# A change to a kernel

A Trainium2 kernel in raw Bass. Each change is traced through the code before it is run; then its result is given, and at the end why.

## The inputs

The reference program's inputs, by name, type and shape:

~~~text
x: float32 [12500, 64]
src: int32 [212500]
dst: int32 [212500]
edge_attr_64: float32 [212500, 64]
edge_type_8: int32 [212500]
L0_gnn_W1: float32 [64, 128]
L0_gnn_b1: float32 [128]
L0_gnn_gamma: float32 [128]
L0_gnn_bn_beta: float32 [128]
L0_gnn_W2: float32 [128, 64]
L0_gnn_b2: float32 [64]
L0_gnn_scale: float32 [1]
L1_gnn_W: float32 [64, 128]
L1_gnn_b: float32 [64]
L2_gnn_W: float32 [64, 64]
L2_gnn_c: float32 [1]
L3_gnn_conv_weights: float32 [8, 4, 64, 16]
L3_gnn_attn_l: float32 [8, 4, 16]
L3_gnn_attn_r: float32 [8, 4, 16]
L3_gnn_h_bias: float32 [64]
~~~

## The kernel

This version passes the check below. Parts that the changes do not touch are left out, as marked.

~~~python
from contextlib import ExitStack
import concourse.bass as bass
from concourse import mybir
F32 = mybir.dt.float32
BF16 = mybir.dt.bfloat16
I32 = mybir.dt.int32
ALU = mybir.AluOpType
ACT = mybir.ActivationFunctionType
AX = mybir.AxisListType.X
N, E, D, H = 12500, 212500, 64, 128
RELS, HEADS, DH = 8, 4, 16
P = 128
NP, NB = 125, 100
TILES = 4
W = P * TILES
SLOTS = 4
CHUNKS = SLOTS * -(-E // (SLOTS * W))
EP = CHUNKS * W
# ... lines 19 to 28 left out
ACC2 = D + 1
BLOCKS = -(-N // P)
BT = 8
RUN_BITS = 4
RUN = 1 << RUN_BITS
PARTS = 8
PC = PER // PARTS
NK = -(-(P * PC + BLOCKS * (RUN - 1)) // (P * RUN))
SORTED = NK * RUN
NT = 16 * -(-(E + PARTS * BLOCKS * (RUN - 1) + BLOCKS * (P - RUN)) // (P * 16))
# ... lines 39 to 41 left out
PERIOD = 23
# ... lines 43 to 46 left out
HOT = STREAMS * BLOCKS
HALVES = 2
STEPS = CHUNKS // HALVES
HALF = STEPS * W
REL_HEADS = RELS * HEADS
IDX_PIECES = 4
BLOCK_PIECES = 4
# ... lines 54 to 56 left out
EPS2 = 1e-15
def build(nc, x, src, dst, edge_attr, edge_type, w0a, b0a, gamma, beta, w0b, b0b, scale0,
          w1, b1, w2, c2, w3, al3, ar3, b3, out):
    with ExitStack() as whole:
# ... lines 61 to 68 left out
        run_g = dram("run_g", ((NT + 1) * P, ACC2), F32)
        acc_g = dram("acc_g", (BLOCKS * P, ACC2), F32)
        upto_d = dram("upto_d", (BLOCKS * P + 1,), F32)
        same = dram("same", (EP,), BF16)
        part = dram("part", (EP,), BF16)
# ... lines 74 to 84 left out
        def sb(name, shape, dt, ctx=whole):
            return ctx.enter_context(nc.sbuf_tensor(name, shape, dt))
        def counter(names, ctx):
            return [nc.alloc_semaphore(name=n) for n in names.split()]
# ... lines 89 to 97 left out
        X = sb("X", [NP, NB, D], F32)
        Hn = sb("Hn", [NP, NB, D], F32)
        T = sb("T", [NP, NB, D], F32)
# ... lines 101 to 105 left out
        final_q = sb("final_q", [BLOCKS, BLOCK_PIECES], I32)
# ... lines 107 to 115 left out
        def bcs(a, at, width=D):
            return a[:, :, None].broadcast_to([NP, at.stop - at.start, width])
# ... lines 118 to 129 left out
        def load_indices(sp, rows, sems, pieces=range(IDX_PIECES)):
# ... lines 131 to 139 left out
            def step(ins):
                count[0] += 1
                ins.then_inc(sem, 1)
                eng.wait_ge(sem, count[0])
            return step
        def layernorm_std(act, small, eps5, var_ready, std_ready, k=1, at=slice(0, NB)):
            act.wait_ge(var_ready, k)
            nc.scalar.activation(small[:, 1, at], small[:, 1, at], ACT.Sqrt, bias=eps5, scale=1.0 / D).then_inc(std_ready, 1)
        def layernorm_relu(dve, step, small, xin, hout, var_ready, std_ready, k=1, at=slice(0, NB)):
            v = nc.vector
            m, r, xa, ha, ta = small[:, 0, at], small[:, 1, at], xin[:, at, :], hout[:, at, :], T[:, at, :]
            step(v.reduce_sum(m, xa, AX))
            step(v.scalar_tensor_tensor(ha, bcs(m, at), -1.0 / D, xa, ALU.mult, ALU.add))
            step(v.tensor_tensor(ta, ha, ha, ALU.mult))
            step(v.reduce_sum(r, ta, AX))
            dve.sem_inc(var_ready, 1)
            dve.wait_ge(std_ready, k)
            step(v.reciprocal(r, r))
            step(v.scalar_tensor_tensor(ha, ha, 0.0, bcs(r, at), ALU.max, ALU.mult))
# ... lines 159 to 173 left out
        with nc.cleanup_on_exit(), ExitStack() as ctx:
# ... lines 175 to 195 left out
            QB = NB // 4
            LN_ACT = 10
            stats = sb("stats", [NP, 2, QB, 6], F32, ctx)
# ... lines 199 to 205 left out
            def quarter(q):
                return slice(q * QB, (q + 1) * QB)
# ... lines 208 to 393 left out
        def slot_free(eng, sem, c, each=1, ago=2):
            if not (isinstance(c, int) and c < ago):
                eng.wait_ge(sem, c * each + (1 - ago) * each)
# ... lines 397 to 403 left out
        def softmax_edges(layer):
            rel = layer == 3
            GW = D + HEADS if rel else D
            AHEAD = 0 if rel else 3
            SCORES = 2
            with nc.cleanup_on_exit(), ExitStack() as ctx:
                def psum(name, shape):
                    return ctx.enter_context(nc.psum_tensor(f"{name}_{layer}", shape, F32))
                def buf(name, shape, dt=F32):
                    return sb(f"{name}_{layer}", shape, dt, ctx)
                def sem(name):
                    return nc.alloc_semaphore(name=f"{name}_{layer}")
# ... lines 416 to 816 left out
        def mean_edges():
            with nc.cleanup_on_exit(), ExitStack() as ctx:
                def buf(name, shape, dt=F32):
                    return sb(f"m_{name}", shape, dt, ctx)
                def psum(name, shape):
                    return ctx.enter_context(nc.psum_tensor(f"m_{name}", shape, F32))
                def sem(name):
                    return nc.alloc_semaphore(name=f"m_{name}")
# ... lines 825 to 872 left out
                with nc.Block() as block:
# ... lines 874 to 972 left out
                    def _(dve):
# ... lines 974 to 992 left out
                            def step(ins):
                                count[0] += 1
                                ins.then_inc(split, 1)
                                dve.wait_ge(split, g * 5 + count[0])
# ... lines 997 to 1003 left out
                        def sort(p, w):
# ... lines 1005 to 1011 left out
                            if g >= 0:
                                buffer_free(dve, g, w)
                                n0, n1 = cum(w), cum(w + 1)
# ... lines 1015 to 1027 left out
                        v.tensor_tensor(X[:, :, :], X[:, :, :], b_row[:, None, :].broadcast_to([NP, NB, D]), ALU.add).then_inc(biased, 1)
# ... lines 1029 to 1032 left out
        def hyperbolic_edges(c_col, inv_sqrt_c):
            with nc.cleanup_on_exit(), ExitStack() as ctx:
                def buf(name, shape, dt=F32):
                    return sb(f"h_{name}", shape, dt, ctx)
                def psum(name, shape):
                    return ctx.enter_context(nc.psum_tensor(f"h_{name}", shape, F32))
                def sem(name):
                    return nc.alloc_semaphore(name=f"h_{name}")
# ... lines 1041 to 1047 left out
                near = buf("near", [P, SLOTS, BT, D + 1])
                rows_d = buf("rows_d", [P, SLOTS, BT, ROW2])
                hot = buf("hot", [P, SLOTS, BT, P])
                hot_t = buf("hot_t", [P, 2, BT * P])
                diff = buf("diff", [P, BT, D])
                dist = buf("dist", [P, BT])
                prod = buf("prod", [P, BT])
# ... lines 1055 to 1063 stand in the diff
                got_near, got_rows, put = ([sem(f"{n}{b}") for b in range(SLOTS)] for n in ("got_near", "got_rows", "put"))
                upright, got_map, placed, spread, cleared, split, compared, turned, moved, expanded, apart, squared, spaced, rooted, bounded, \
                    weighed, messaged, multiplied, ran, u_step, c_turn, d_step, r_step, l_step, issue, issue_a, pe_turn, got_idx = (sem(n) for n in (
                        "upright got_map placed spread cleared split compared turned moved expanded apart squared spaced rooted bounded "
                        "weighed messaged multiplied ran u_step c_turn d_step r_step l_step issue issue_a pe_turn got_idx").split())
                HB = BT // 2
# ... lines 1070 to 1073 left out
                with nc.Block() as block:
                    @block.sync
                    def _(sp):
                        sp.dma_start(block_s[:, :], block_g.rearrange("(a n) -> a n", a=1)).then_inc(got_map, 16)
                        sp.dma_start(goes_on[:, :], goes_g.rearrange("(a n) -> a n", a=1).broadcast_to([P, NT])).then_inc(got_map, 16)
                        sp.wait_ge(got_map, 32)
                        def load_blocks(c, b, r):
# ... lines 1081 to 1084 left out
                            for k, at in enumerate(blocks):
                                sp.dma_start(near[:, b, k, :], table2[bass.ds(at * P, P), 0:D + 1]).then_inc(got_near[b], 16)
# ... lines 1087 to 1091 left out
                    def _(pool):
                        pool.iota(place[:, :], pattern=[[1, P]], base=1, channel_multiplier=0,
                                  allow_small_or_imprecise_dtypes=True).then_inc(placed, 1)
                        for c in range(CHB):
# ... lines 1096 to 1099 left out
                            for k in range(BT):
                                pool.indirect_dma_start(
                                    out=rows_d[:, b, k, :], out_offset=None, in_=table2,
                                    in_offset=bass.IndirectOffsetOnAxis(ap=idx_d[:, c * BT + k:c * BT + k + 1], axis=0)).then_inc(got_rows[b], 16)
                    @block.tensor
                    def _(pe):
                        for t in range(2):
                            if t:
                                pe.wait_ge(split, 1)
                            for q in range(8 * t, min(8 * t + 8, TALL)):
                                n = min(P, NT - q * P)
                                mm = nc.tensor.transpose(ps_hot[:, q % 8 // 4, q % 4 * P:q % 4 * P + n], recs[0:n, q, :], ident[0:n, 0:n])
                            mm.then_inc(upright, 1)
                        pe.wait_ge(split, 2)
                        def add_up(c, b, r):
# ... lines 1115 to 1117 left out
                            for k in range(BT):
                                mm = nc.tensor.matmul(ps_sum[:, k // HB, (k % HB) * ACC2:(k % HB + 1) * ACC2], hot[:, b, k, :],
                                                      rows_d[:, b, k, D + 1:ROW2], start=True, stop=True)
                            mm.then_inc(multiplied, 1)
                        def turn_hot(c, b, r):
# ... lines 1123 to 1125 left out
                            for k in range(BT):
                                mm = nc.tensor.transpose(ps_hot[:, k // HB, (k % HB) * P:(k % HB + 1) * P], hot[:, b, k, :], ident[:, :])
                            mm.then_inc(turned, 1)
                        def expand(c, b, r):
                            pe.wait_ge(got_near[b], r * 16 * BT + 16 * BT)
                            slot_free(pe, apart, c, ago=1)
                            pe.wait_ge(moved, c + 1)
                            pe.sem_inc(pe_turn, 1)
                            for k in range(BT):
                                mm = nc.tensor.matmul(ps_src[:, k // HB, (k % HB) * (D + 1):(k % HB + 1) * (D + 1)],
                                                      hot_t[:, b % 2, k * P:(k + 1) * P], near[:, b, k, :], start=True, stop=True)
                            mm.then_inc(expanded, 1)
                        steps(pe, CHB, (3, add_up), (1, expand), (0, turn_hot))
                    @block.scalar
                    def _(act):
                        a = nc.scalar
                        act.wait_ge(placed, 1)
                        a.activation(ps_place[:, :].rearrange("p (k n) -> p k n", n=P),
                                     place[:, None, :].broadcast_to([P, W // P, P]), ACT.Copy).then_inc(spread, 1)
# ... lines 1145 to 1147 left out
                        def root(c, b, r):
                            act.wait_ge(spaced, c + 1)
                            a.activation(ratio[:, b % 2, :], ratio[:, b % 2, :], ACT.Sqrt).then_inc(rooted, 1)
                        def move(c, b, r):
                            act.wait_ge(turned, c + 1)
                            slot_free(act, expanded, c)
                            a.activation(hot_t[:, b % 2, :].rearrange("p (t n) -> p t n", t=2), ps_hot[:, :, :], ACT.Copy).then_inc(moved, 1)
# ... lines 1155 to 1163 stand in the diff
                            act.dma_start(run_g[bass.ds(c * (P * BT), P * BT), :].rearrange("(k n) f -> n k f", k=BT),
                                          run[:, b, :, :]).then_inc(put[b], 16)
                        steps(act, CHB, (2, square), (2, root), (2, weigh), (0, move), (3, store))
                        for b in range(SLOTS):
                            act.wait_ge(put[b], 16 * len(range(b, CHB, SLOTS)))
                    @block.vector
                    def _(dve):
                        v = nc.vector
                        v.memset(run[:, SLOTS - 1, BT - 1, :], 0.0).then_inc(cleared, 1)
# ... lines 1173 to 1175 left out
                        def chain(sem, c, length):
                            count = [0]
                            def step(ins):
                                count[0] += 1
                                assert count[0] <= length
                                ins.then_inc(sem, 1)
                                dve.wait_ge(sem, c * length + count[0])
                            return step
                        for t in range(2):
# ... lines 1185 to 1189 left out
                            for h in range(2):
                                m = min(W, n - h * W)
                                ins = v.tensor_copy(rec_i[:, h * W:h * W + m], ps_hot[:, h, 0:m])
                            ins.then_inc(split, 1)
# ... lines 1194 to 1199 left out
                        def compare(c, b, r):
                            slot_free(dve, multiplied, c, ago=SLOTS)
                            dve.sem_inc(c_turn, 1)
                            for t in range(2):
                                ins = v.tensor_tensor(hot[:, b, t * HB:(t + 1) * HB, :], ps_place[:, :].rearrange("p (k n) -> p k n", n=P),
                                                      loc[:, bass.ds(c * BT + t * HB, HB)][:, :, None].broadcast_to([P, HB, P]), ALU.is_equal)
                            ins.then_inc(compared, 1)
                        def differ(c, b, r):
                            dve.wait_ge(expanded, c + 1)
                            dve.wait_ge(got_rows[b], r * 16 * BT + 16 * BT)
# ... lines 1210 to 1212 left out
                            v.tensor_tensor(by_halves(diff[:, :, :]), halves_of(ps_src, D + 1)[:, :, :, 0:D],
                                            by_halves(rows_d[:, b, :, :])[:, :, :, 0:D], ALU.subtract).then_inc(apart, 1)
                        def distances(c, b, r):
# ... lines 1216 to 1223 left out
                            v.tensor_tensor(ratio[:, b % 2, :], dist[:, :], prod[:, :], ALU.mult).then_inc(spaced, 1)
                        def ratios(c, b, r):
                            step = chain(r_step, c, 4)
                            q = ratio[:, b % 2, :]
                            dve.wait_ge(rooted, c + 1)
                            step(v.tensor_scalar(q, q, 1e-8, CLIP, ALU.max, ALU.min))
                            step(v.tensor_scalar(low[:, :], q, 1.0, None, ALU.add))
                            step(v.tensor_scalar(high[:, :], q, -1.0, 1.0, ALU.mult, ALU.add))
                            step(v.reciprocal(low[:, :], low[:, :]))
                            v.tensor_tensor(q, high[:, :], low[:, :], ALU.mult).then_inc(bounded, 1)
# ... lines 1234 to 1240 stand in the diff
                            for k in range(BT):
                                slot_free(dve, ran, c * BT + k if isinstance(c, int) else c * BT + k, ago=1)
                                before = run[:, b, k - 1, :] if k else run[:, (b - 1) % SLOTS, BT - 1, :]
                                v.scalar_tensor_tensor(run[:, b, k, :], before, goes_on[:, bass.ds(c * BT + k, 1)],
                                                       ps_sum[:, k // HB, (k % HB) * ACC2:(k % HB + 1) * ACC2], ALU.mult, ALU.add) \
                                    .then_inc(ran, 1)
                        steps(dve, CHB, (2, differ), (3, messages), (0, compare), (2, distances), (2, ratios), (3, runs))
        def scatter_runs(pool, sem):
            for g in range(PARTS):
                for k in range(NK):
                    pool.indirect_dma_start(out=perm, out_offset=bass.IndirectOffsetOnAxis(ap=dest[:, g, k:k + 1], axis=0),
                                            in_=in_runs[:, g, k * RUN:(k + 1) * RUN], in_offset=None).then_inc(sem, 16)
        def gather_last(pool, into, table, sems, ends):
            for b in range(NB):
                pool.indirect_dma_start(out=into[:, b, :], out_offset=None, in_=table,
                                        in_offset=bass.IndirectOffsetOnAxis(ap=last_edge[:, b:b + 1], axis=0)) \
                    .then_inc(sems[sum(b >= end for end in ends)], 16)
        GROUP = 4
# ... lines 1259 to 1264 stand in the diff
            return slice(q * FIFTH, (q + 1) * FIFTH)
        def fifths(lo, hi):
            return slice(lo * FIFTH, hi * FIFTH)
        EQUAL = tuple(range(FIFTH, NB + 1, FIFTH))
# ... lines 1269 to 1283 stand in the diff
                    self.ps_t = ctx.enter_context(nc.psum_tensor(f"{name}_ps_t", [K, 2, 512], F32))
                self.ps_y = ctx.enter_context(nc.psum_tensor(f"{name}_ps_y", [NP, 2, 2 if self.wide else 1, 512], F32))
# ... lines 1286 to 1325 stand in the diff
            return a.rearrange("(p a) -> p a", a=1)
        def spread_row(a, parts):
            return a.rearrange("(a n) -> a n", a=1).broadcast_to([parts, a.shape[0]])
        def finish_softmax():
            with nc.cleanup_on_exit(), ExitStack() as ctx:
# ... lines 1331 to 1333 left out
                G = big[0:NP, :].rearrange("p (b f) -> p b f", b=NB)
                Y = big[:, 0:N]
# ... lines 1336 to 1342 left out
                stats = sb("n0_stats", [NP, max(b - a for a, b in zip((0,) + UNEQUAL, UNEQUAL)), 6], F32, ctx)
                scale_c = sb("scale_c", [NP, 1], F32, ctx)
                eps_h = sb("eps_h", [H, 1], F32, ctx)
                ps_t = ctx.enter_context(nc.psum_tensor("n0_ps_t", [D, 2, 512], F32))
                ps_y = ctx.enter_context(nc.psum_tensor("n0_ps_y", [H, 2, 512], F32))
                ps_z = ctx.enter_context(nc.psum_tensor("n0_ps_z", [NP, 2, 512], F32))
                gathered = counter("n0_gathered0 n0_gathered1 n0_gathered2 n0_gathered3 n0_gathered4", ctx)
                got_w, ran, sq_ready, rooted, u_ready, turned, moved, hidden, biased, divided, var_done, \
                    squared, std_out, scaled, relued, z_ready, z_taken, var_ready, std_ready, normed, put, a_step = counter(
# ... lines 1352 to 1384 left out
                COLS = GROUP * NP
                def ring(g):
# ... lines 1387 to 1650 left out
        def atanh_over(dve, step, sem_in, sem_out, k, y, norm, s, out_f, at=slice(0, NB)):
# ... lines 1652 to 1670 left out
        def logarithms(act, sem_in, sem_out, k, s, at=slice(0, NB)):
# ... lines 1672 to 1674 left out
        def norms(dve, step, src_rows, out_n, sem_in, sem_out, k, at=slice(0, NB)):
            step(nc.vector.tensor_tensor(T[:, at, :], src_rows, src_rows, ALU.mult))
            step(nc.vector.reduce_sum(out_n, T[:, at, :], AX))
            dve.sem_inc(sem_in, 1)
            dve.wait_ge(sem_out, k)
# ... lines 1680 to 1685 left out
        def finish_mean():
            with nc.cleanup_on_exit(), ExitStack() as ctx:
                TURNS = 3
                RING = TURNS * FIFTH
                G = sb("G1", [NP, RING, 2 * D], F32, ctx)
# ... lines 1691 to 1719 left out
                with nc.Block() as block:
# ... lines 1721 to 1845 left out
                    def _(dve):
# ... lines 1847 to 1856 left out
                        def aggregate(q):
                            at, here = fifth(q), fifth(q % TURNS)
# ... lines 1859 to 1861 left out
                        def normalize(q):
                            at = fifth(q)
                            m, r, mid, dev = less_mean, s[:, 1, at], s[:, 0, at], by_std
                            mean_e, mean_o, m2_e, m2_o = stats[:, :, 1], stats[:, :, 4], stats[:, :, 2], stats[:, :, 5]
                            for j in range(FIFTH):
                                ins = v.bn_stats(stats[:, j, :], X[:, q * FIFTH + j, :])
# ... lines 1868 to 1879 left out
                        def table_of(h):
                            at, k = thirds[h], at_third[h]
                            q, g = table[:, at, 0:D], table[:, at, D + 2:ROW2]
                            f1, f2, t1, n1, k_ = s1[:, at], s2[:, at], tmp[:, at], tn[:, at], k1[:, at]
                            here = slice(0, at.stop - at.start)
# ... lines 1885 to 1892 left out
                            dve.sem_inc(ask_root, 1)
                            dve.wait_ge(root, 2 * k + 1)
# ... lines 1895 to 1909 left out
                            dve.sem_inc(ask_root, 1)
                            dve.wait_ge(root, 2 * k + 2)
                            clip_norm(step, nf[:, at], CLIP, f1, t1)
                            step(v.tensor_scalar(t1, nf[:, at], sc_, None, ALU.mult))
                            atanh_over(dve, step, ask_log, logged, 2 * h + 2, t1, nf[:, at], s, k_, at)
                            step(v.tensor_tensor(f1, f1, k_, ALU.mult))
                            step(v.tensor_scalar(by_log[:, here], f1, sc_, None, ALU.mult))
                            step(v.scalar_tensor_tensor(g, q, EPS2, bcs(by_log[:, here], at), ALU.add, ALU.mult))
                            dve.sem_inc(tabled, 1)
                        def lengths(n_squares, n_roots, out_n, at):
                            dve.wait_ge(squared, n_squares)
# ... lines 1921 to 1926 stand in the diff
                            if q == FIRST:
                                table_of(0)
                            lin1.take(dve, lambda g, y: v.tensor_tensor(
                                X[:, g * GROUP:(g + 1) * GROUP, :], X[:, g * GROUP:(g + 1) * GROUP, :],
                                y[:, 0, 0:GROUP * D].rearrange("p (b f) -> p b f", f=D), ALU.add), q * EACH, (q + 1) * EACH)
                            dve.wait_ge(lin1.taken, (q + 1) * EACH)
# ... lines 1933 to 1952 left out
        def finish_hyperbolic():
            with nc.cleanup_on_exit(), ExitStack() as ctx:
                acc = sb("acc_s", [NP, NB, ACC2], F32, ctx)
                w_p = sb("w3_all", [P, RELS, ROW3], F32, ctx)
# ... lines 1957 to 1962 left out
                dst_o = sb("dst_o", [P, NB, RELS, HEADS], F32, ctx)
                lin3 = Linear(ctx, "lin3", D, RELS * ROW3, tall=P)
                got_acc = counter("n2_got_acc0 n2_got_acc1 n2_got_acc2 n2_got_acc3", ctx)
                got_w, ran, var_ready, std_ready, ask_root, root, ask_tanh, tanhed, ask_exp, exped, h_ready, blank = counter(
                    "n2_got_w n2_ran n2_var_ready n2_std_ready n2_ask_root n2_root n2_ask_tanh n2_tanhed "
# ... lines 1968 to 1978 stand in the diff
                    def _(sp):
                        for r in range(RELS):
                            sp.dma_start(w_all[:, r, HEADS:HEADS + D].rearrange("p (h d) -> p h d", h=HEADS),
                                         w3[r].rearrange("h i d -> i h d")).then_inc(got_w, 16)
                        for t, a in ((al, al3), (ar, ar3)):
                            sp.dma_start(t[:, :], spread_row(a.rearrange("r h d -> (r h d)"), D)).then_inc(got_w, 16)
                        by_block = acc_g.rearrange("(b j n) f -> b j (n f)", b=BLOCKS, j=BLOCK_PIECES)
                        for j in range(BLOCK_PIECES):
                            sp.wait_ge(got_sums[j], 16)
                            for some in (slice(0, BLOCKS - BLOCKS % 16), slice(BLOCKS - BLOCKS % 16, BLOCKS)):
                                sp.dma_start(by_block[some, j, :], sums_b[some, j, :]).then_inc(kept, 16)
                        sp.wait_ge(kept, 32 * BLOCK_PIECES)
                        for q in range(QUARTERS):
                            for some in (slice(0, EVEN), slice(EVEN, NP)):
                                sp.dma_start(acc[some, quarter(q), :], nodes(acc_g[0:N, :])[some, quarter(q), :]).then_inc(got_acc[q], 16)
                        t3s = table3s.rearrange("(p b r) f -> p b (r f)", p=NP, b=NB)
                        for g in range(NB):
                            sp.wait_ge(copied, g + 1)
                            for some in (slice(0, EVEN), slice(EVEN, NP)):
                                sp.dma_start(t3s[some, g, :], rows_o[some, g % DEEP, :, :].rearrange("p r f -> p (r f)")).then_inc(put[g % DEEP], 16)
                        for b in range(DEEP):
# ... lines 2000 to 2014 stand in the diff
                            pool.indirect_dma_start(
                                out=at_first, out_offset=bass.IndirectOffsetOnAxis(ap=first_row[:, g:g + 1], axis=0),
                                in_=dst_o[:, g, :, :].rearrange("p r f -> p (r f)"), in_offset=None).then_inc(put_v, 16)
                        pool.wait_ge(put_v, 16 * NB)
                    @block.tensor
                    def _(pe):
# ... lines 2021 to 2027 stand in the diff
                        def power(q):
                            act.wait_ge(ask_exp, q + 1)
                            a.activation(T[:, quarter(q), :], T[:, quarter(q), :], ACT.Exp).then_inc(exped, 1)
                        def length(q):
                            act.wait_ge(ask_root, q + 1)
                            a.activation(zn[:, quarter(q)], zn[:, quarter(q)], ACT.Sqrt).then_inc(root, 1)
                        def bend(q):
                            act.wait_ge(ask_tanh, q + 1)
                            a.activation(th[:, quarter(q)], tmp[:, quarter(q)], ACT.Tanh).then_inc(tanhed, 1)
                        def deviation(q):
                            layernorm_std(act, s, eps5[:, :], var_ready, std_ready, q + 1, quarter(q))
                        def take(g):
                            act.wait_ge(lin3.multiplied, g + 1)
                            if g >= DEEP:
                                act.wait_ge(put[g % DEEP], 32 * (g // DEEP))
                            both = lin3.ps_y[:, g % 2, :, 0:RELS * ROW3 // 2].rearrange("p t (r f) -> p t r f", f=ROW3)
                            a.activation(rows_o[:, g % DEEP, :, :].rearrange("p (t r) f -> p t r f", t=2), both[:, :, :, 0:SRC3],
# ... lines 2045 to 2100 stand in the diff
                G_p = sb("G3", [P, NB, 2 * D], F32, ctx)
                G = G_p[0:NP, :, :]
                inverse = sb("inverse", [NP, FIFTH, HEADS], F32, ctx)
                factor = ctx.enter_context(nc.psum_tensor("n3_factor", [NP, FIFTH, HEADS], F32))
                gathered = counter("n3_gathered0 n3_gathered1 n3_gathered2 n3_gathered3 n3_gathered4", ctx)
                ran, done, put = counter("n3_ran n3_done n3_put", ctx)
                with nc.Block() as block:
                    @block.sync
                    def _(sp):
                        for q in range(FIFTHS):
                            sp.wait_ge(done, q + 1)
                            sp.dma_start(nodes(out)[:, fifth(q), :], X[:, fifth(q), :]).then_inc(put, 16)
# ... lines 2113 to 2119 left out
                    def _(dve):
                        v = nc.vector
                        step = stepper(dve, ran)
                        for q in range(FIFTHS):
                            at = fifth(q)
                            dve.wait_ge(gathered[q], 16 * FIFTH)
                            den, msg = G[:, at, 0:D:DH], G[:, at, D:2 * D]
# ... lines 2127 to 2163 left out
~~~

## The check

Each version is built for the chip and then run in the instruction-level simulator with its race detector on. The run must end, and the outputs must be finite and agree with the reference within bounds. A version can fail by a data race, a semaphore race, a deadlock, NaN or inf, wrong values, a read of memory that it has not written, or a refusal by the build. The simulator fills memory that was never written with NaN and refuses most reads of bytes that still belong to an earlier tile.

## Change 1, to the kernel above

~~~diff
--- before.py
+++ after.py
@@ -1055,9 +1055,9 @@
                 ratio = buf("ratio", [P, 2, BT])
                 low = buf("low", [P, BT])
                 high = buf("high", [P, BT])
-                weight = buf("weight", [P, 2, BT])
                 run = buf("run", [P, SLOTS, BT, ACC2])
                 ps_place = psum("ps_place", [P, W])
+                weight = psum("ps_weight", [P, W])[:, 0:BT]
                 ps_hot = psum("ps_hot", [P, 2, W])
                 ps_src = psum("ps_src", [P, 2, W])
                 ps_sum = psum("ps_sum", [P, 2, W])
@@ -1155,9 +1155,9 @@
                         def weigh(c, b, r):
                             act.wait_ge(bounded, c + 1)
                             a.activation(ratio[:, b % 2, :], ratio[:, b % 2, :], ACT.Ln).then_inc(l_step, 1)
-                            slot_free(act, messaged, c)
+                            slot_free(act, messaged, c, ago=1)
                             act.wait_ge(l_step, c + 1)
-                            a.activation(weight[:, b % 2, :], ratio[:, b % 2, :], ACT.Exp, scale=inv_sqrt_c[:, :]).then_inc(weighed, 1)
+                            a.activation(weight, ratio[:, b % 2, :], ACT.Exp, scale=inv_sqrt_c[:, :]).then_inc(weighed, 1)
                         def store(c, b, r):
                             act.wait_ge(ran, c * BT + BT)
                             act.sem_inc(issue_a, 1)
@@ -1234,7 +1234,7 @@
                         def messages(c, b, r):
                             dve.wait_ge(weighed, c + 1)
                             v.tensor_tensor(rows_d[:, b, :, D + 1:ROW2], rows_d[:, b, :, D + 1:ROW2],
-                                            weight[:, b % 2, :, None].broadcast_to([P, BT, ACC2]), ALU.mult).then_inc(messaged, 1)
+                                            weight[:, :, None].broadcast_to([P, BT, ACC2]), ALU.mult).then_inc(messaged, 1)
                         def runs(c, b, r):
                             dve.wait_ge(multiplied, c + 1)
                             slot_free(dve, put[b], r, each=16, ago=1)
@@ -1259,6 +1259,7 @@
         GROUPS = NB // GROUP
         DEEP = 4
         QUARTERS = 4
+        PIECE_ROWS = P // BLOCK_PIECES
         FIFTHS = 5
         FIFTH = NB // FIFTHS
         def fifth(q):
@@ -1269,15 +1270,15 @@
         UNEQUAL = (24, 48, 72, 92, 100)
         def piece(q):
             return slice(UNEQUAL[q - 1] if q else 0, UNEQUAL[q])
+        AT_QUARTERS = (0, 20, 44, 72, NB)
         def quarter(q):
-            return slice(q * (NB // QUARTERS), (q + 1) * (NB // QUARTERS))
+            return slice(AT_QUARTERS[q], AT_QUARTERS[q + 1])
         class Linear:
             def __init__(self, ctx, name, K, M, banks_of=None, tall=None):
                 self.K, self.M = K, M
                 self.banks = -(-GROUP * M // 512)
                 self.wide = self.banks > 1
-                self.n = NB if self.wide else GROUPS
-                self.per = 1 if self.wide else GROUP
+                self.products = GROUP if self.wide else 1
                 if banks_of:
                     self.ps_t = banks_of.ps_t[0:K, :, :]
                 else:
@@ -1286,40 +1287,44 @@
                 self.rows_t = sb(f"{name}_rows_t", [tall or K, 2, GROUP, NP], F32, ctx)
                 self.turned, self.moved, self.multiplied, self.taken = counter(
                     f"{name}_turned {name}_moved {name}_multiplied {name}_taken", ctx)
-            def pe(self, pe, rows, weights, lo=0, hi=None, ring=NB):
-                hi = hi or self.n
+            def pe(self, pe, rows, weights, lo=0, hi=GROUPS, ring=NB):
                 for g in range(lo, hi + 1):
                     if g < hi:
                         if g >= 2:
                             pe.wait_ge(self.moved, g - 1)
-                        for k in range(self.per):
-                            mm = nc.tensor.transpose(self.ps_t[:, g % 2, k * NP:(k + 1) * NP], rows[:, (g * self.per + k) % ring, :],
+                        for k in range(GROUP):
+                            mm = nc.tensor.transpose(self.ps_t[:, g % 2, k * NP:(k + 1) * NP], rows[:, (g * GROUP + k) % ring, :],
                                                      ident[0:NP, 0:NP])
                         mm.then_inc(self.turned, 1)
                     if g > lo:
                         h = g - 1
                         pe.wait_ge(self.moved, h + 1)
-                        if h >= 2:
-                            pe.wait_ge(self.taken, h - 1)
-                        for k in range(self.per):
-                            if self.wide:
+                        if self.wide:
+                            for k in range(GROUP):
+                                b = h * GROUP + k
+                                if b >= 2:
+                                    pe.wait_ge(self.taken, b - 1)
                                 for half in range(2):
-                                    mm = nc.tensor.matmul(self.ps_y[:, h % 2, half, 0:self.M // 2], self.rows_t[:, h % 2, k, :],
+                                    mm = nc.tensor.matmul(self.ps_y[:, b % 2, half, 0:self.M // 2], self.rows_t[:, h % 2, k, :],
                                                           weights[:, half * self.M // 2:(half + 1) * self.M // 2],
                                                           start=True, stop=True)
-                            else:
+                                mm.then_inc(self.multiplied, 1)
+                        else:
+                            if h >= 2:
+                                pe.wait_ge(self.taken, h - 1)
+                            for k in range(GROUP):
                                 mm = nc.tensor.matmul(self.ps_y[:, h % 2, 0, k * self.M:(k + 1) * self.M],
                                                       self.rows_t[:, h % 2, k, :], weights, start=True, stop=True)
-                        mm.then_inc(self.multiplied, 1)
-            def act(self, act, lo=0, hi=None):
-                for g in range(lo, hi or self.n):
+                            mm.then_inc(self.multiplied, 1)
+            def act(self, act, lo=0, hi=GROUPS):
+                for g in range(lo, hi):
                     act.wait_ge(self.turned, g + 1)
                     if g >= 2:
-                        act.wait_ge(self.multiplied, g - 1)
-                    nc.scalar.activation(self.rows_t[0:self.K, g % 2, 0:self.per, :].rearrange("p k n -> p (k n)"),
-                                         self.ps_t[:, g % 2, 0:self.per * NP], ACT.Copy).then_inc(self.moved, 1)
-            def take(self, dve, use, lo=0, hi=None):
-                for g in range(lo, hi or self.n):
+                        act.wait_ge(self.multiplied, (g - 1) * self.products)
+                    nc.scalar.activation(self.rows_t[0:self.K, g % 2, :, :].rearrange("p k n -> p (k n)"),
+                                         self.ps_t[:, g % 2, 0:GROUP * NP], ACT.Copy).then_inc(self.moved, 1)
+            def take(self, dve, use, lo=0, hi=GROUPS):
+                for g in range(lo, hi):
                     dve.wait_ge(self.multiplied, g + 1)
                     use(g, self.ps_y[:, g % 2, :, :]).then_inc(self.taken, 1)
         def col(a):
@@ -1921,6 +1926,8 @@
                             step(v.reduce_sum(out_n, T[:, at, :], AX))
                             dve.sem_inc(ask_root, 1)
                             dve.wait_ge(root, n_roots)
+                        dve.wait_ge(got_final, 16)
+                        step(v.tensor_scalar(final_q[:, :], final_q[:, :], PIECE_ROWS.bit_length() - 1, None, ALU.logical_shift_right))
                         aggregate(0)
                         for q in range(FIFTHS):
                             at, here, k = fifth(q), fifth(q % TURNS), ordinal(q)
@@ -1968,11 +1975,14 @@
                     "n2_ask_exp n2_exped n2_h n2_blank", ctx)
                 put = counter("n2_put0 n2_put1 n2_put2 n2_put3", ctx)
                 put_v, copied = counter("n2_putv n2_copied", ctx)
-                PIECE_ROWS = P // BLOCK_PIECES
                 sums_b = sb("sums_b", [BLOCKS, BLOCK_PIECES, PIECE_ROWS * ACC2], F32, ctx)
                 got_sums = counter("n2_got_sums0 n2_got_sums1 n2_got_sums2 n2_got_sums3", ctx)
-                numbered, kept = counter("n2_numbered n2_kept", ctx)
-                EACH = NB // QUARTERS
+                kept, = counter("n2_kept", ctx)
+                MOST = max(b - a for a, b in zip(AT_QUARTERS, AT_QUARTERS[1:]))
+                stats = sb("n2_stats", [NP, MOST, 6], F32, ctx)
+                factors = ctx.enter_context(nc.psum_tensor("n2_factors", [NP, 4, P], F32))
+                product = ctx.enter_context(nc.psum_tensor("n2_product", [NP, 512], F32))
+                ADDED = 512 // D
                 den, fac, tmp, zn, th, nf = (s[:, j, :] for j in range(4, 10))
                 with nc.Block() as block:
                     @block.sync
@@ -2000,15 +2010,12 @@
                             sp.wait_ge(put[b], 32 * NB // DEEP)
                     @block.gpsimd
                     def _(pool):
-                        pool.memset(w_p[D:P, :, :], 0.0).then_inc(blank, 1)
-                        pool.wait_ge(blank, 1)
-                        pool.memset(lin3.rows_t[D:P, :, :, :], 0.0).then_inc(blank, 1)
-                        pool.wait_ge(blank, 2)
-                        pool.wait_ge(numbered, 1)
                         for j in range(BLOCK_PIECES):
                             pool.indirect_dma_start(out=sums_b[:, j, :], out_offset=None,
                                                     in_=run_g.rearrange("(t n) f -> t (n f)", n=PIECE_ROWS),
                                                     in_offset=bass.IndirectOffsetOnAxis(ap=final_q[:, j:j + 1], axis=0)).then_inc(got_sums[j], 16)
+                        pool.memset(w_p[D:P, :, :], 0.0).then_inc(blank, 1)
+                        pool.memset(lin3.rows_t[D:P, :, :, :], 0.0).then_inc(blank, 1)
                         pool.memset(dst_o[NP - NP % 32:P, :, :, :], 0.0).then_inc(blank, 1)
                         for g in range(NB):
                             pool.wait_ge(lin3.taken, g + 1)
@@ -2021,7 +2028,8 @@
                         pe.wait_ge(blank, 3)
                         for q in range(QUARTERS):
                             pe.wait_ge(h_ready, q + 1)
-                            lin3.pe(pe, Hn, w_p[:, :, :].rearrange("p r f -> p (r f)"), q * EACH, (q + 1) * EACH)
+                            lin3.pe(pe, Hn, w_p[:, :, :].rearrange("p r f -> p (r f)"),
+                                    AT_QUARTERS[q] // GROUP, AT_QUARTERS[q + 1] // GROUP)
                     @block.scalar
                     def _(act):
                         a = nc.scalar
@@ -2045,56 +2053,93 @@
                                          ACT.Copy).then_inc(copied, 1)
                             a.activation(dst_o[0:NP, g, :, :].rearrange("p (t r) f -> p t r f", t=2), both[:, :, :, SRC3:ROW3],
                                          ACT.Copy).then_inc(lin3.taken, 1)
-                        chain = (power, length, bend, deviation)
-                        for part in chain:
+                        chain = {0: power, 7: length, 10: bend, 18: deviation}
+                        for part in chain.values():
                             part(0)
                         act.wait_ge(blank, 3)
+                        def take_group(q, h):
+                            for g in range(h * GROUP, (h + 1) * GROUP):
+                                if q + 1 < QUARTERS and g - AT_QUARTERS[q] in chain:
+                                    chain[g - AT_QUARTERS[q]](q + 1)
+                                take(g)
                         for q in range(QUARTERS):
-                            for g in range(q * EACH, (q + 1) * EACH):
-                                at, rest = divmod(g - q * EACH, EACH // len(chain))
-                                if rest == 0 and at < len(chain) and q + 1 < QUARTERS:
-                                    chain[at](q + 1)
+                            first, end = AT_QUARTERS[q] // GROUP, AT_QUARTERS[q + 1] // GROUP
+                            for g in range(first, end):
                                 lin3.act(act, g, g + 1)
-                                if g > q * EACH:
-                                    take(g - 1)
-                            take((q + 1) * EACH - 1)
+                                if g > first:
+                                    take_group(q, g - 1)
+                            take_group(q, end - 1)
                     @block.vector
                     def _(dve):
                         v = nc.vector
                         step = stepper(dve, ran)
                         c_, sc_, isc_, clip_c_ = (c_cols[0:NP, j:j + 1] for j in range(4))
-                        v.tensor_scalar(final_q[:, :], final_q[:, :], PIECE_ROWS.bit_length() - 1, None,
-                                        ALU.logical_shift_right).then_inc(numbered, 1)
                         dve.wait_ge(got_w, 16 * (RELS + 2))
                         for t, ats in ((al, (0, HEADS + D)), (ar, (SRC3,))):
                             step(v.tensor_tensor(wa[:, :, :], w_all[:, :, HEADS:HEADS + D], t[:, :].rearrange("p (r f) -> p r f", r=RELS), ALU.mult))
                             for at in ats:
                                 step(v.reduce_sum(w_all[:, :, at:at + HEADS], wa[:, :, :].rearrange("p r (h d) -> p r h d", h=HEADS), AX))
+                        def elu_parts(q):
+                            at = quarter(q)
+                            n, A = at.stop - at.start, acc[:, at, 1:ACC2]
+                            by_den = factors[:, 0, 0:n]
+                            dve.wait_ge(got_acc[q], 32)
+                            step(v.tensor_scalar(den[:, at], acc[:, at, 0], 1e-16, None, ALU.add))
+                            step(v.reciprocal(by_den, den[:, at]))
+                            step(v.scalar_tensor_tensor(T[:, at, :], A, 0.0, bcs(by_den, at), ALU.min, ALU.mult))
+                            dve.sem_inc(ask_exp, 1)
+                            step(v.scalar_tensor_tensor(Hn[:, at, :], A, 0.0, bcs(by_den, at), ALU.max, ALU.mult))
+                        def moments(rows, n):
+                            for j in range(n):
+                                ins = v.bn_stats(stats[:, j, :], rows[:, j, :])
+                            step(ins)
+                            return (stats[:, 0:n, j] for j in (1, 4, 2, 5))
+                        elu_parts(0)
                         for q in range(QUARTERS):
                             at = quarter(q)
-                            dve.wait_ge(got_acc[q], 32)
-                            z, t, A = Hn[:, at, :], T[:, at, :], acc[:, at, :]
+                            n, z = at.stop - at.start, Hn[:, at, :]
                             f1, f2, t1, n1 = fac[:, at], nf[:, at], tmp[:, at], zn[:, at]
-                            step(v.tensor_scalar(den[:, at], A[:, :, 0], 1e-16, None, ALU.add))
-                            step(v.reciprocal(f1, den[:, at]))
-                            step(v.tensor_tensor(z, A[:, :, 1:ACC2], bcs(f1, at), ALU.mult))
-                            step(v.tensor_scalar(t, z, 0.0, None, ALU.min))
-                            dve.sem_inc(ask_exp, 1)
-                            step(v.tensor_scalar(z, z, 0.0, None, ALU.max))
+                            less_mean, by_std, by_f = (factors[:, j, 0:n] for j in range(1, 4))
                             dve.wait_ge(exped, q + 1)
-                            step(v.scalar_tensor_tensor(z, t, -1.0, z, ALU.add, ALU.add))
-                            step(v.tensor_scalar(z, z, EPS2, None, ALU.add))
-                            norms(dve, step, z, n1, ask_root, root, q + 1, at)
+                            step(v.scalar_tensor_tensor(z, T[:, at, :], -1.0, z, ALU.add, ALU.add))
+                            mean_e, mean_o, m2_e, m2_o = moments(z, n)
+                            step(v.tensor_scalar(f1, mean_e, EPS2, None, ALU.add))
+                            step(v.tensor_scalar(f2, mean_o, EPS2, None, ALU.add))
+                            step(v.tensor_tensor(f1, f1, f1, ALU.mult))
+                            step(v.tensor_tensor(f2, f2, f2, ALU.mult))
+                            step(v.tensor_tensor(f1, f1, f2, ALU.add))
+                            step(v.tensor_tensor(t1, m2_e, m2_o, ALU.add))
+                            step(v.scalar_tensor_tensor(n1, f1, float(D // 2), t1, ALU.mult, ALU.add))
+                            dve.sem_inc(ask_root, 1)
+                            dve.wait_ge(root, q + 1)
                             clip_norm(step, n1, clip_c_, f1, t1)
                             step(v.tensor_scalar(t1, n1, sc_, None, ALU.mult))
                             dve.sem_inc(ask_tanh, 1)
                             step(v.reciprocal(f2, t1))
                             step(v.tensor_tensor(f1, f1, f2, ALU.mult))
+                            if q + 1 < QUARTERS:
+                                elu_parts(q + 1)
                             dve.wait_ge(tanhed, q + 1)
-                            step(v.tensor_tensor(f1, f1, th[:, at], ALU.mult))
-                            step(v.tensor_tensor(z, z, bcs(f1, at), ALU.mult))
-                            step(v.tensor_tensor(X[:, at, :], X[:, at, :], z, ALU.add))
-                            layernorm_relu(dve, step, s, X, Hn, var_ready, std_ready, q + 1, at)
+                            step(v.tensor_tensor(by_f, f1, th[:, at], ALU.mult))
+                            for b in range(0, n, ADDED):
+                                m = min(ADDED, n - b)
+                                some = product[:, 0:m * D].rearrange("p (b f) -> p b f", f=D)
+                                step(v.scalar_tensor_tensor(some, z[:, b:b + m, :], EPS2, by_f[:, b:b + m, None].broadcast_to([NP, m, D]),
+                                                            ALU.add, ALU.mult))
+                                here = slice(at.start + b, at.start + b + m)
+                                step(v.tensor_tensor(X[:, here, :], X[:, here, :], some, ALU.add))
+                            mean_e, mean_o, m2_e, m2_o = moments(X[:, at, :], n)
+                            r, mid = s[:, 1, at], s[:, 0, at]
+                            step(v.tensor_tensor(mid, mean_e, mean_o, ALU.subtract))
+                            step(v.tensor_tensor(mid, mid, mid, ALU.mult))
+                            step(v.tensor_tensor(r, m2_e, m2_o, ALU.add))
+                            step(v.scalar_tensor_tensor(r, mid, float(D // 4), r, ALU.mult, ALU.add))
+                            dve.sem_inc(var_ready, 1)
+                            step(v.tensor_tensor(less_mean, mean_e, mean_o, ALU.add))
+                            step(v.scalar_tensor_tensor(z, bcs(less_mean, at), -0.5, X[:, at, :], ALU.mult, ALU.add))
+                            dve.wait_ge(std_ready, q + 1)
+                            step(v.reciprocal(by_std, r))
+                            step(v.scalar_tensor_tensor(z, z, 0.0, bcs(by_std, at), ALU.max, ALU.mult))
                             dve.sem_inc(h_ready, 1)
         def finish_relational():
             with nc.cleanup_on_exit(), ExitStack() as ctx:
~~~

### Trace

1. Hunks in order.
- H1: `weight` goes from SBUF [P,2,BT] to a PSUM tensor [P,W], columns 0:BT, one slot.
- H2: `weigh` waits on `messaged` with ago=1 and writes the PSUM `weight`.
- H3: `messages` reads the PSUM `weight` broadcast.
- H4: `PIECE_ROWS` moves outward.
- H5/H6: `AT_QUARTERS` = (0,20,44,72,100); `Linear` always transposes 4 rows per group; the wide form increments `multiplied` per row b.
- H7: the shift of `final_q` moves into finish_mean, after `dve.wait_ge(got_final, 16)`.
- H8: `numbered` is removed; new `stats`, PSUM `factors` [NP,4,P] and `product` [NP,512].
- H9: Pool gathers come first; the waits on `blank` between memsets are removed.
- H10: PE ranges in groups.
- H11: new ACT schedule and a rewritten DVE chain with `bn_stats`.

2. PSUM in hyperbolic_edges. W = 512 fp32 = one bank. The printed tensors take ps_place 1 + weight 1 + ps_hot 2 + ps_src 2 + ps_sum 2 = 8 of 8 banks. Lines 1041 to 1047 are left out. The count fits exactly.

3. The single `weight` slot. `slot_free` with ago=1 gives `wait_ge(messaged, c)`, skipped for c=0. For c=1 the Exp write waits for messaged ≥ 1, the end of messages(0). messages(c) waits for weighed ≥ c+1, so ACT and DVE never share the bank. Can it deadlock? At step s DVE runs messages(s-3) before ratios(s-2), and the `messaged` wait of weigh(s-2) needs only messages(s-3), which needs weigh(s-3) from the step before. There is no cycle. The operands are an fp32 PSUM write and one PSUM input, both legal.

4. Linear, wide (lin3).
- `ps_t` half = 4·125 = 500 ≤ 512 columns. Transposes for g wait for moved ≥ g-1, which is the copy of g-2 out of the same half.
- The ACT copy of g waits for multiplied ≥ (g-1)·4: g=2 needs 4 (group 0 done), g=24 needs 92 (rows 0..91, groups 0..22). This closes the `rows_t` reuse.
- Matmul b waits for taken ≥ b-1, which is take(b-2), the last reader of `ps_y[:, b%2]`.
- Quarter 0 covers groups 0..4. PE order: T0, T1, M0(b=0..3), T2, M1. ACT order: act0, act1, take0..3, act2. M0 b=2 needs take0, which needs multiplied ≥ 1 and follows act1, which needs T1, already issued. T2 needs act0.
- Quarter 1 starts with T5, which needs moved ≥ 4; act5 needs multiplied ≥ 16. Both counts are reached in quarter 0.
- All boundaries 20, 44, 72, 100 divide by 4. The narrow form has products = 1 and the same arithmetic as before.

5. PSUM in finish_hyperbolic. `ps_t` 2 + `ps_y` 2·2 = 4 + `factors` (4·128·4 B = 2 KiB) 1 + `product` 1 = 8. Lines 1957 to 1962 are left out. Only DVE touches the two new banks, and each access sits in a `step`. MOST = 28 ≤ 128. Every new instruction has at most one PSUM input: `bcs(by_den)` with SBUF `A`, `by_f` with SBUF `z`, `some` with SBUF `X`.

6. The ACT chain, offsets 0, 7, 10, 18. The offset g - AT[q] reaches 19 in the shortest quarter, so all four fire for q = 0, 1, 2, and quarter 0 runs up front. ACT order: P0 L0 B0 D0, then P1 L1 B1 D1, and so on. DVE posts ask_exp(q+1) inside quarter q after ask_tanh(q). DVE quarter 1 waits for exped ≥ 2; P1 sits before take(0) and needs only elu_parts(1) and h_ready ≥ 1. L1 before take(7) needs exped 2 only. PE waits on takes, but DVE does not wait on PE within the quarter. No cycle appears.

7. SBUF reuse. elu_parts(q+1) writes `T` and `Hn` only in quarter q+1, where PE reads after h_ready ≥ q+2. ACT reads `T` after ask_exp, posted after a stepped write. `tmp` is read by bend after ask_tanh while DVE only reads it; its next write is in another quarter. `r` = s[:,1] is written, handed over by var_ready, and read after std_ready. `den`, `fac` and the rest are s[:,4..9], apart from s[:,0..1]. `by_den` is column group 0, so it does not overwrite `by_f` (group 3). `stats` is rewritten by `bn_stats` only after stepped reads.

8. Values.
- Exp input: min(A,0)/den equals min(A/den,0) for den > 0, and den is a sum of Exp weights plus 1e-16.
- The norm is Σ(z+ε)² = m2_e + m2_o + 32·((mean_e+ε)² + (mean_o+ε)²), matching `D // 2`.
- The variance sum is m2_e + m2_o + 16·(mean_e−mean_o)², matching `D // 4`; the 1/D scale is in `layernorm_std`.
- The negated mean, added to `X`, is −0.5·(mean_e+mean_o).
- The Trainium skill does not say the `bn_stats` layout. Indices 1, 4, 2, 5 agree with the names in `normalize`.
- With ADDED = 8, n=20 runs 8, 8, 4 and n=28 runs 8, 8, 8, 4, each within 512 columns.

9. `final_q` (H7, H9). The shift is a stepped DVE write after got_final ≥ 16, and the gathers read it two blocks later. The declaration of `got_final` and the writer of `final_q` are left out. A wait for exactly 16 fits one DMA into this tile.

10. Pool after H9. Three memsets now increment `blank` with no wait between them, and they write disjoint tensors. PE and ACT each wait for blank ≥ 3, the full count, which only all three increments meet. The removed waits at 1 and 2 were the only printed intermediate ones. Does another engine touch `w_p` early? DVE writes `w_all`, whose definition is left out; its [D, RELS, ·] use matches partitions 0:D, apart from the memset's D:P. `dst_o` partitions 96:128 are zeroed before ACT's takes through blank ≥ 3. The removed `numbered` wait guarded only the shift, which has moved. `put` still counts 32 per row, and take(g) is called once for each g in 0..99, in order.

11. Weighing. No certain fault was found. The riskiest new access is the single-slot PSUM `weight`, closed by `slot_free(act, messaged, c, ago=1)` and `dve.wait_ge(weighed, c + 1)`. Next come the two exact 8-bank totals and the moved shift, which rest partly on lines left out. On the printed lines the version should pass.

Verdict before the run: it passes the check (chance of passing: 73 in 100).

### Result

The version failed with a data race.

~~~text
RaceCondition: Serialization hazard (Pool instruction with Q7 core 2 writing SBUF partitions 96-111 then Pool instruction with Q7 core 0 writing SBUF partitions 96-111): the earlier instruction is Pool instruction #5517 and engine Pool is only synchronized with Pool instructions through #5511 when the current instruction issues; two Q7 cores both reading, or both writing, the same 16 SBUF partitions at the same time can corrupt data and hang the Pool engine (seen on trn2 hardware). Make the Pool engine wait for the earlier instruction's completion before it issues the current one.
Earlier instruction:
I-57525 :  PL Memset out=[dt.float32@lin3_rows_t_set+64000:[[1000, 64], [1, 1000]]] mode=Const constant=0  update:S[n2_blank]++1
Current instruction:
I-57526 :  PL Memset out=[dt.float32@dst_o_set+307200:[[3200, 32], [1, 3200]]] mode=Const constant=0  update:S[n2_blank]++1
~~~

## Trying a fix

The message names two adjacent Pool memsets. The earlier, #5517, fills `lin3.rows_t[D:P, :, :, :]`: offset 64000 over a row of 1000 is partition 64, so its third core, core 2, writes 96-111. The current one fills `dst_o[NP - NP % 32:P, :, :, :]`: 307200 / 3200 = 96, so core 0 writes 96-111 too. Pool is synchronized only through #5511. The change deleted `pool.wait_ge(blank, 2)` between them; the tensors being disjoint does not keep two cores off the same partitions. The `w_p` memset also starts at 64 and has the same conflict with `dst_o`, but not with `rows_t`, whose cores coincide with its own. One wait for both earlier memsets, just before the third, suffices; the waits for 3 on PE and ACT come too late to order Pool.

~~~diff
--- before.py
+++ after.py
@@ -2017,4 +2017,5 @@
                         pool.memset(w_p[D:P, :, :], 0.0).then_inc(blank, 1)
                         pool.memset(lin3.rows_t[D:P, :, :, :], 0.0).then_inc(blank, 1)
+                        pool.wait_ge(blank, 2)
                         pool.memset(dst_o[NP - NP % 32:P, :, :, :], 0.0).then_inc(blank, 1)
                         for g in range(NB):
~~~

Count 2 needs both earlier memsets to complete, and the third increment is ordered after the wait, so neither the core hazard nor a semaphore race remains there. PE and ACT still reach 3. The gathers stay first and the wait depends on nothing but the two memsets, so no deadlock arises. The remaining risk is a later fault that this one hid, in the DVE chain, the `Linear` counts or the ACT schedule, though those counts close on the printed lines. Chance of passing: 85 in 100.

The patched version passed the check.

The run confirms that one wait for 2 before the `dst_o` memset is enough for the check, with no wait between the `w_p` and `rows_t` memsets; the patched version was not run on a chip. It cures the fault and gives up only the overlap of the third memset with the first two. Gathers first and the missing wait for 1 stay as changed. The other hunks passed together; none was tested alone.

## Why change 1 failed

The deciding rule comes from the message: two Q7 cores must not both read, or both write, the same 16 SBUF partitions at the same time, whichever tensors they touch. The Trainium skill, "GPSIMD Engine Reference", agrees that consecutive Pool instructions are no barrier between cores. The message says that corruption and hangs were seen on trn2. In the passing kernel `pool.wait_ge(blank, 2)` stood before the third memset and ordered it after both others.

The trace in hindsight. Step 10 visited the lines and closed them wrongly: "Three memsets now increment `blank` with no wait between them, and they write disjoint tensors." It assumed that disjoint bytes need no order on Pool, then looked only at other engines: the consumers' wait for 3 and an early use of `w_p`. It noted that the waits at 1 and 2 were removed without asking what they guarded; they are Pool waiting on its own memsets, which points at ordering among its cores. The step even named partitions 96:128 for `dst_o` and D:P for `w_p`, but never set the two ranges side by side.

Step 11 ranked the PSUM `weight` as the riskiest access and left the Pool memsets out of its list. The bank totals and the semaphore counts of steps 2 to 5 recount correctly on the printed lines, and the patched version, which keeps them, passed.

To carry over. When a change removes waits between Pool instructions, adjacent or not, compare the partition ranges and start partitions of what they read and of what they write, not only their tensors. Two memsets that overlap in partitions from different starts needed a completion wait here although their bytes were disjoint.
